# Rescheduling the split-precision down projections: which experts are divided, which engine takes the remainders, and where heads and remainders sit in the expert loop

A Trainium2 kernel in raw Bass, reviewed for correctness before it was run.

## The reference

~~~python
import numpy as np
import jax
import jax.numpy as jnp
def _softmax(x, axis=-1):
    return jax.nn.softmax(x, axis=axis)
def _gelu(x):
    return jax.nn.gelu(x, approximate=True)
def _silu(x):
    return jax.nn.silu(x)
def _sigmoid(x):
    return jax.nn.sigmoid(x)
def _layernorm(x, axis=-1, eps=1e-05):
    m = jnp.mean(x, axis=axis, keepdims=True)
    v = jnp.var(x, axis=axis, keepdims=True)
    return (x - m) / jnp.sqrt(v + eps)
def _scatter_add(tgt, idx, src, axis=0):
    return tgt.at[idx].add(src)
def _segment_sum(src, seg, n):
    return jax.ops.segment_sum(src, seg, n)
kernel_name = 'mk_xattn_ffn_d1_seqx_r8_e49411'
def setup_inputs(seed: int=0):
    np.random.seed(seed)
    _w = jnp.asarray
    def _rec_inputs():
        import jax
        import jax.numpy as jnp
        _rk = jax.random.key(seed)
        x = -0.000125 + 0.9999 * jax.random.normal(jax.random.fold_in(_rk, 1), (8, 256, 128), jnp.float32)
        _lenS = 256 - jax.random.randint(jax.random.fold_in(_rk, 7), (8,), 0, max(1, 256 // 4) + 1, jnp.int32)
        _lenS2 = 256 - jax.random.randint(jax.random.fold_in(_rk, 8), (8,), 0, max(1, 256 // 4) + 1, jnp.int32)
        _ctx_768P = jax.random.normal(jax.random.fold_in(_rk, 11), (8, 16, 96), jnp.float32)
        _ctx_768c = jax.random.dirichlet(jax.random.fold_in(_rk, 511), 0.3 * jnp.ones((16,), jnp.float32), (8, 256))
        _ctx_768t = jnp.einsum('bsk,bkd->bsd', _ctx_768c, _ctx_768P)
        _ctx_768t = _ctx_768t * jax.lax.rsqrt(jnp.mean(jnp.square(_ctx_768t)) + 1e-12) * 0.953939
        ctx_768 = -5.15168e-05 + 0.999825 * (_ctx_768t + 0.3 * jax.random.normal(jax.random.fold_in(_rk, 611), (8, 256, 96), jnp.float32))
        return (x, ctx_768)
    x, ctx_768 = _rec_inputs()
    def _L0_xattn_setup():
        import jax, jax.numpy as jnp
        import numpy as np
        EPS = 1e-05
        key = jax.random.key(seed)
        ks = jax.random.split(key, 6)
        B, Nq, Nk, Dq, Dk = (16, 256, 256, 128, 96)
        s = lambda d: 1.0 / np.sqrt(d)
        return {'q': jax.random.normal(ks[0], (B, Nq, Dq), dtype=jnp.float32), 'k': jax.random.normal(ks[1], (B, Nk, Dk), dtype=jnp.float32), 'Wq': jax.random.normal(ks[2], (Dq, Dq), dtype=jnp.float32) * s(Dq), 'Wk': jax.random.normal(ks[3], (Dq, Dk), dtype=jnp.float32) * s(Dk), 'Wv': jax.random.normal(ks[4], (Dq, Dk), dtype=jnp.float32) * s(Dk), 'Wo': jax.random.normal(ks[5], (Dq, Dq), dtype=jnp.float32) * s(Dq)}
    _L0_xattn_all = _L0_xattn_setup()
    _L0_xattn_in = {k: v for k, v in _L0_xattn_all.items() if k in ('Wq', 'Wk', 'Wv', 'Wo')}
    del _L0_xattn_all
    def _L0_ffn_setup():
        import jax, jax.numpy as jnp
        import numpy as np
        D_MODEL = 128
        FFN = 128
        N_EXPERTS = 8
        N_SHARED = 1
        TOP_K = 2
        B, S = (2, 256)
        def _swiglu(h):
            a, b = jnp.split(h, 2, axis=-1)
            return jax.nn.silu(a) * b
        key = jax.random.key(seed)
        ks = jax.random.split(key, 12)
        sc = 0.02
        return {'x': jax.random.normal(ks[0], (B, S, D_MODEL), dtype=jnp.float32), 'gate_w': jax.random.normal(ks[1], (D_MODEL, N_EXPERTS), dtype=jnp.float32) * sc, 'gate_b': jnp.zeros((N_EXPERTS,), dtype=jnp.float32), 'sw1': jax.random.normal(ks[2], (N_SHARED, D_MODEL, 2 * FFN), dtype=jnp.float32) * sc, 'sb1': jnp.zeros((N_SHARED, 2 * FFN), dtype=jnp.float32), 'sw2': jax.random.normal(ks[3], (N_SHARED, FFN, D_MODEL), dtype=jnp.float32) * sc, 'sb2': jnp.zeros((N_SHARED, D_MODEL), dtype=jnp.float32), 'rw1': jax.random.normal(ks[4], (N_EXPERTS, D_MODEL, 2 * FFN), dtype=jnp.float32) * sc, 'rb1': jnp.zeros((N_EXPERTS, 2 * FFN), dtype=jnp.float32), 'rw2': jax.random.normal(ks[5], (N_EXPERTS, FFN, D_MODEL), dtype=jnp.float32) * sc, 'rb2': jnp.zeros((N_EXPERTS, D_MODEL), dtype=jnp.float32)}
    _L0_ffn_all = _L0_ffn_setup()
    _L0_ffn_in = {k: v for k, v in _L0_ffn_all.items() if k in ('gate_w', 'gate_b', 'sw1', 'sb1', 'sw2', 'sb2', 'rw1', 'rb1', 'rw2', 'rb2')}
    del _L0_ffn_all
    return {'x': x, 'ctx_768': ctx_768, 'L0_xattn_Wq': _L0_xattn_in['Wq'], 'L0_xattn_Wk': _L0_xattn_in['Wk'], 'L0_xattn_Wv': _L0_xattn_in['Wv'], 'L0_xattn_Wo': _L0_xattn_in['Wo'], 'L0_ffn_gate_w': _L0_ffn_in['gate_w'], 'L0_ffn_gate_b': _L0_ffn_in['gate_b'], 'L0_ffn_sw1': _L0_ffn_in['sw1'], 'L0_ffn_sb1': _L0_ffn_in['sb1'], 'L0_ffn_sw2': _L0_ffn_in['sw2'], 'L0_ffn_sb2': _L0_ffn_in['sb2'], 'L0_ffn_rw1': _L0_ffn_in['rw1'], 'L0_ffn_rb1': _L0_ffn_in['rb1'], 'L0_ffn_rw2': _L0_ffn_in['rw2'], 'L0_ffn_rb2': _L0_ffn_in['rb2']}
def reference(x, ctx_768, L0_xattn_Wq, L0_xattn_Wk, L0_xattn_Wv, L0_xattn_Wo, L0_ffn_gate_w, L0_ffn_gate_b, L0_ffn_sw1, L0_ffn_sb1, L0_ffn_sw2, L0_ffn_sb2, L0_ffn_rw1, L0_ffn_rb1, L0_ffn_rw2, L0_ffn_rb2):
    import jax
    import jax.numpy as jnp
    def _L0_xattn_ref(q, k, Wq, Wk, Wv, Wo):
        import jax, jax.numpy as jnp
        import numpy as np
        EPS = 1e-05
        query = q @ Wq.T
        key_p = k @ Wk.T
        value = k @ Wv.T
        sim = jnp.einsum('bqd,bkd->bqk', query, key_p)
        mean = jnp.mean(sim, axis=(1, 2), keepdims=True)
        var = jnp.var(sim, axis=(1, 2), keepdims=True)
        sim = (sim - mean) * jax.lax.rsqrt(var + EPS)
        attn = jax.nn.softmax(sim, axis=-1)
        out = jnp.einsum('bqk,bkd->bqd', attn, value)
        return out @ Wo.T
    def _L0_ffn_ref(x, gate_w, gate_b, sw1, sb1, sw2, sb2, rw1, rb1, rw2, rb2):
        import jax, jax.numpy as jnp
        import numpy as np
        D_MODEL = 128
        FFN = 128
        N_EXPERTS = 8
        N_SHARED = 1
        TOP_K = 2
        B, S = (2, 256)
        def _swiglu(h):
            a, b = jnp.split(h, 2, axis=-1)
            return jax.nn.silu(a) * b
        hs = jnp.einsum('bsd,ndf->nbsf', x, sw1) + sb1[:, None, None, :]
        shared_out = jnp.einsum('nbsf,nfd->bsd', _swiglu(hs), sw2) + sb2.sum(0)
        probs = jax.nn.softmax(x @ gate_w + gate_b, axis=-1)
        topk_probs, topk_idx = jax.lax.top_k(probs, TOP_K)
        cw = jnp.sum(jax.nn.one_hot(topk_idx, N_EXPERTS, dtype=x.dtype) * topk_probs[..., None], axis=2)
        hr = jnp.einsum('bsd,edf->ebsf', x, rw1) + rb1[:, None, None, :]
        out_e = jnp.einsum('ebsf,efd->ebsd', _swiglu(hr), rw2) + rb2[:, None, None, :]
        routed_out = jnp.einsum('ebsd,bse->bsd', out_e, cw)
        return shared_out + routed_out
    x = x + _L0_xattn_ref(_layernorm(x, axis=-1), ctx_768, L0_xattn_Wq, L0_xattn_Wk, L0_xattn_Wv, L0_xattn_Wo)
    x = x + _L0_ffn_ref(_layernorm(x, axis=-1), L0_ffn_gate_w, L0_ffn_gate_b, L0_ffn_sw1, L0_ffn_sb1, L0_ffn_sw2, L0_ffn_sb2, L0_ffn_rw1, L0_ffn_rb1, L0_ffn_rw2, L0_ffn_rb2)
    return x
_drawn_inputs = setup_inputs
def setup_inputs(seed=0):
    import zlib
    import numpy as np
    out = dict(_drawn_inputs(seed))
    spreads = {'L0_ffn_gate_b': (0.0, 0.561),
     'L0_ffn_sb1': (0.0, 0.8),
     'L0_ffn_sb2': (0.0, 0.381),
     'L0_ffn_rb1': (0.0, 0.8),
     'L0_ffn_rb2': (0.0, 0.365)}
    factors = {'L0_ffn_gate_w': 3.262,
     'L0_ffn_sw1': 8.0,
     'L0_ffn_sw2': 8.0,
     'L0_ffn_rw1': 8.0,
     'L0_ffn_rw2': 8.0}
    for name, (base, spread) in spreads.items():
        noise = np.random.default_rng([zlib.crc32(name.encode()), seed]).standard_normal(out[name].shape)
        drawn = base * np.exp(spread * noise) if base else spread * noise
        out[name] = jnp.asarray(drawn.astype(out[name].dtype))
    for name, factor in factors.items():
        out[name] = (out[name] * factor).astype(out[name].dtype)
    return out
~~~

## The kernel before

This version passed the check below.

Parts that the change does not touch are left out, as marked.

~~~python
from contextlib import ExitStack
import concourse.bass as bass
from concourse import mybir
F32 = mybir.dt.float32
F32R = mybir.dt.float32r
ALU = mybir.AluOpType
ACT = mybir.ActivationFunctionType
X = mybir.AxisListType.X
P = 128
EPS = 1e-5
TINY = 2.0 ** -125
def xattn_moe_kernel(nc, x, ctx, wq, wk, wv, wo, gate_w, gate_b, sw1, sb1, sw2, sb2, rw1, rb1, rw2, rb2, out):
    B, S, D = x.shape
    DC = ctx.shape[2]
    E = rw1.shape[0]
    NX = E + 1
    FF = rw2.shape[1]
    IB = S // P
    CB = 2
    TC = CB * IB
    N = TC * P
    C = B // CB
    HEAD_ROWS, REST_ROWS, ROWS_END = 64, 96, 112
    BY_PRODUCT = 2
    assert D == P and FF == P and N == 512 and NX % 3 == 0
    with ExitStack() as stack:
        def sb(name, shape, dt=F32):
            return stack.enter_context(nc.sbuf_tensor(name, shape, dt))
        def sem(name):
            return stack.enter_context(nc.semaphore(name))
        bank = [stack.enter_context(nc.psum_tensor(f"bank{i}", [P, 512], F32)) for i in range(8)]
# ... lines 32 to 95 left out
        cw_dram = nc.dram_tensor("cw_dram", [C, E, N], F32).ap()
# ... lines 97 to 133 left out
            return slice(TC * c, TC * (c + 1))
        def per_token(v, shape):
            return v.unsqueeze(2).broadcast_to(shape)
        CW_B, OUT_B, PROB, LATE = bank[3], bank[4], bank[5:7], bank[7]
        TOKENS = LATE
        TILE_BANKS = [LATE, *PROB, OUT_B]
        FOUR_BANKS_FROM, TOKENS_AT = 4, 7
        def hid(n, half):
            if n < FOUR_BANKS_FROM:
                return bank[(2 * n + half) % 3]
            return bank[((3, 0), (2, 1))[half][(n - FOUR_BANKS_FROM) % 2]]
        def early(c):
            return bank[3:5] if c == 1 else PROB
        def values(c):
            return bank[2 - c] if c <= 1 else PROB[0]
        def groups(c):
            return [[0], [1]] if c == 0 else [[0, 1]]
        def upto(c, g):
            return g + 1 if c == 0 else c + CB
        def upto_batch(c, j):
            return j + 1 if c == 0 else c + CB
        def done(c):
            return c + CB
        def batch_tiles(js):
            return range(IB * js[0], IB * (js[-1] + 1))
        def batch_cols(js):
            return slice(S * js[0], S * (js[-1] + 1))
        def u_groups(c):
            return [[0], [1]] if c <= 1 else [[0, 1]]
        def u_count(c, j):
            return CB * c + j + 1 if c <= 1 else c + CB + 1
        def u_bank(c, g):
            return bank[2] if c <= 1 and g == 1 else early(c)[1]
        def late(c, g):
            return bank[2] if c == 0 and g == 1 else LATE
        def average(c):
            return bank[0] if c == 1 else LATE
        GROUPS = [(0, 1), (1, 3), (3, 6), (6, NX)]
        CW_GROUPS = [(0, 1), (1, 2), (2, 4), (4, E)]
        def by_product(c, e):
            return c == 0 and 1 <= e <= BY_PRODUCT
        def arrivals(c, g):
            return c + 1 if CW_GROUPS[g][0] >= BY_PRODUCT else c
        def cw_group(e):
            return next(g for g, (lo, hi) in enumerate(CW_GROUPS) if lo <= e - 1 < hi)
        def group_of(e):
            return next(g for g, (lo, hi) in enumerate(GROUPS) if lo <= e < hi)
        def w1_parts(g):
            lo, hi = GROUPS[g]
            return w1_head[:, lo:hi, :], w1_rest[:, lo:hi, :], w1_sb[:, lo:hi, :]
        PE_AT = {'transpose_inputs': [-4, 1], 'project_u': [-4, 2], 'project_v': [-4, 2], 'scores': [-3, 1], 'scores_average': [-1, 4], 'attend': [3, 4], 'transpose_x2': [6, 4], 'router': [7, 4], 'transpose_cw': [10, 4], 'transpose_prob': [1, 4]}
        ACT_AT = {'input_copies': [-4, 1], 'u_copies': [-4, 1], 'v_copies': [-4, 1], 'exponentials': [0, 2], 'normalise': [5, 1], 'prob_copies': [2, 2], 'x2_heads': [7, 0], 'router_exp': [9, 1], 'cw_copy': [10, 1]}
        DVE_AT = {'first_statistics': [-8, 0], 'statistics_0': [-4, 2], 'x2_rests': [7, 0], 'statistics_1': [-2, 0], 'variance': [-1, 1], 'scale': [-1, 2], 'residual': [3, 2], 'second_shift': [4, 2], 'router_logits': [8, 0], 'router_select': [8, 2], 'router_weights': [9, 0]}
        POOL_AT = {'first_rstd': [-9, 1], 'scores_rstd': [-1, 1], 'second_rstd': [4, 0]}
        OPENING = {("exponentials", 1), ("transpose_prob", 1), ("prob_copies", 1), ("router_exp", 0),
                   ("transpose_inputs", 2), ("input_copies", 2), ("project_u", 2), ("u_copies", 2),
                   ("router_weights", 0), ("first_statistics", 2), ("project_v", 2), ("v_copies", 2),
                   ("transpose_cw", 0), ("cw_copy", 0), ("attend", 1)}
        EARLIER = 2
        def slot_of(c, slot):
            if c == 0:
                return slot - NX
            n = (c - 1) * NX + slot - EARLIER
            return max(n, 0) if c >= 2 else n
        def due(table, n, place):
            return [(piece, c) for piece, (slot, where) in table.items() for c in range(C)
                    if where == place and slot_of(c, slot) == n and (piece, c) not in OPENING]
        def parts(n):
            return [(0, slice(0, N))] if n < NX * C - 1 else [(h, slice(h * N // 2, (h + 1) * N // 2)) for h in range(2)]
        def out_parts(c):
            return parts(NX * (c + 1) - 1)
        LAST = NX * C - 1
        STRAIGHT = 2
        UNREAD = 6
        DOWN_BEHIND, CLOSE_FROM = 3, NX * (C - 1) + 1
        DIVIDED_OF = [(8,), (0, 1, 2, 7, 8), (0, 7, 8), range(NX - STRAIGHT)]
        DIVIDED = [n for n in range(NX * C) if n % NX in DIVIDED_OF[n // NX]]
        BY_POOL = [n for n in DIVIDED if n < NX * (C - 1) and n % NX != NX - 2]
        BY_DVE = [n for n in DIVIDED if n not in BY_POOL]
        def parts_slot(m):
            return m + 2 if m < NX * (C - 1) else m + 1
        def heads_in(n, ahead):
            return [m for m in DIVIDED if parts_slot(m) == n and ahead == (m < NX * (C - 1))]
        def pool_rests_in(n):
            return [m for m in BY_POOL if parts_slot(m) == n]
        def dve_rests_in(n):
            return [m for m in BY_DVE if parts_slot(m) == n]
        def weighted(n):
            c, e = n // NX, n % NX
            return E * c + e - c
        def in_bank(n):
            return FOUR_BANKS_FROM <= n < LAST and n % NX >= (1 if n < NX else 2)
        def downs_in(n):
            return [m for m in range(n - DOWN_BEHIND, n - 1) if m >= 0 and m == n - (2 if m >= CLOSE_FROM else DOWN_BEHIND)]
        W2_GROUPS = [(0, 5), (5, NX)]
        def divided(n):
            return DIVIDED.index(n) + 1
        block = stack.enter_context(nc.Block())
        @block.sync
        def _(sp):
            def load_x(c):
                sp.dma_start(x_sb[:, tiles(c), :].rearrange("p (b i) d -> p b i d", i=IB),
                             x_dram[:, CB * c:CB * (c + 1)]).then_inc(x_in[c], 16)
            def load_ctx(c):
                sp.dma_start(ctx_sb[:, tiles(c), :].rearrange("p (b i) d -> p b i d", i=IB),
                             ctx_dram[:, CB * c:CB * (c + 1)]).then_inc(ctx_in[c], 16)
            load_ctx(0)
            load_x(0)
            load_x(1)
            load_ctx(1)
            sp.dma_start(gate_w_sb[:, :], gate_w).then_inc(gate_in, 16)
            sp.dma_start(w1_sb[:, 0, :], sw1[0]).then_inc(sw1_in, 16)
            sp.dma_start(b1_rows[0:1, :], sb1).then_inc(small_in, 16)
            sp.dma_start(b1_rows[1:NX, :], rb1).then_inc(small_in, 16)
            sp.dma_start(w1_sb[:, 1:NX, :], rw1.rearrange("e d f -> d e f")).then_inc(rw1_in, 16)
            load_ctx(2)
            load_x(2)
            sp.dma_start(gate_b_sb[:, :], gate_b.partition_broadcast(P)).then_inc(small_in, 16)
            sp.dma_start(w2_sb[:, 0, :], sw2[0]).then_inc(w2_in, 16)
            sp.dma_start(w2_sb[:, 1:NX, :], rw2.rearrange("e f d -> f e d")).then_inc(w2_in, 16)
            sp.wait_ge(consts_ready, 1)
            for at in (HEAD_ROWS, HEAD_ROWS + E, REST_ROWS, REST_ROWS + E):
                sp.dma_start(b2_rows[at:at + E, :], rb2).then_inc(b2_in, 16)
            sp.dma_start(sb2_col[:, :], sb2.rearrange("a d -> d a")).then_inc(b2_in, 16)
            load_x(3)
            load_ctx(3)
            def spread_weights(c):
                sp.wait_ge(cwrow_sb, c + 1)
                sp.dma_start(cw_dram[c], cw_rows[:, c % 2, :]).then_inc(cw_out, 16)
                sp.wait_ge(cw_out, 16 * (c + 1))
                for g, (lo, hi) in enumerate(CW_GROUPS):
                    if arrivals(c, g) == 0:
                        continue
                    if arrivals(c, g) >= 2:
                        if hi == 1:
                            sp.wait_ge(act_sb, NX * (c - 1) + 2)
                        else:
                            sp.wait_ge(scaled_sb, E * (c - 1) + hi - (c - 1))
                    sp.dma_start(cw_all[:, lo:hi, :], cw_dram[c, lo:hi].partition_broadcast(P)).then_inc(cw_in[g], 16)
            spread_weights(0)
            for c in range(C):
                if c + 1 < C:
                    spread_weights(c + 1)
                if len(out_parts(c)) == 1:
                    sp.wait_ge(final_sb, c + 1)
                    sp.dma_start(out_dram[c], x1[:, tiles(c), :].rearrange("p (b i) d -> p b (i d)", i=IB)).then_inc(stored, 16)
                else:
                    for h in range(CB):
                        t = TC * c + IB * h
                        sp.wait_ge(final_sb, c + IB * (h + 1))
                        sp.dma_start(out_dram[c, :, h], x1[:, t:t + IB, :].rearrange("p i d -> p (i d)")).then_inc(stored, 16)
            sp.wait_ge(stored, 16 * (C + 1))
        @block.gpsimd
        def _(pool):
            order = [0]
            def wait_own(ins):
                order[0] += 1
                ins.then_inc(pool_order, 1)
                pool.wait_ge(pool_order, order[0])
            def first_rstd(c):
                pool.wait_ge(ln_var[0], c + 1)
                if c >= 2:
# ... lines 296 to 371 left out
        def _(scalar):
# ... lines 373 to 447 left out
            def w2_heads(g):
                lo, hi = W2_GROUPS[g]
                scalar.wait_ge(w2_in, 32)
                copy(w2_head[:, lo:hi, :], w2_sb[:, lo:hi, :]).then_inc(w2_head_sb, 1)
            def act_heads(n):
                scalar.wait_ge(act_sb, n + 1)
                scalar.wait_ge(y_ps, n - 2)
                copy(act_head[:, n % 3, :], act[:, n % 4, :]).then_inc(act_head_sb, 1)
            def expert_silu(c, e):
                n, k = NX * c + e, e % 3
                scalar.wait_ge(a_ps, n + 1)
                if n >= 3:
                    scalar.wait_ge(act_sb, n - 2)
                for _, cols in parts(n):
                    silu_out = hid(n, 0)[:, cols] if in_bank(n) else silu[:, k, cols]
                    scalar.activation(silu_out, hid(n, 0)[:, cols], ACT.Silu, bias=b1_cols[:, 0, e:e + 1]).then_inc(silu_sb, 1)
            def out_bias(c):
                scalar.wait_ge(y_ps, NX * (c + 1) - (STRAIGHT if c == C - 1 else 0))
                if c >= 1:
                    scalar.wait_ge(tok_ps, c)
                for _, cols in out_parts(c):
                    scalar.activation(out_t[:, cols], OUT_B[:, cols], ACT.Identity, bias=sb2_col[:, :]).then_inc(outt_sb, 1)
            for dst, src in ((wk_sb, wk), (wq_sb, wq)):
                scalar.dma_start(dst[:, :], src).then_inc(qk_in, 16)
            scalar.dma_start(wo_sb[:, :], wo).then_inc(wo_in, 16)
            scalar.dma_start(wv_sb[:, :], wv).then_inc(wv_in, 16)
            ctx_copy(0)
            x_copy(0)
            u_copy(0)
            scalar.wait_ge(setup_ps, 1)
            copy(wo_t[:, :], bank[0][:, 0:D]).then_inc(setup_sb, 1)
            scalar.wait_ge(gate_in, 16)
            copy(gate_parts[:, 0, :], gate_w_sb[:, :]).then_inc(gate_head_sb, 1)
            scalar.wait_ge(sw1_in, 16)
            w1_heads(0)
            scalar.wait_ge(setup_ps, 2)
            copy(vo_w[:, :], bank[0][0:DC, D:2 * D]).then_inc(setup_sb, 1)
            ctx_copy(1)
            v_copy(0)
            x_copy(1)
            u_copy(1)
            exponentials(0)
            prob_copy(0)
            prob_copy(1)
            scalar.wait_ge(rw1_in, 16)
            w1_heads(1)
            w1_heads(2)
            x_copy(2)
            scalar.wait_ge(small_in, 16 * 3)
            scalar.wait_ge(setup_ps, 3)
            scalar.wait_ge(simavg_ps, 2)
            copy(b1_cols[:, :, :].rearrange("p h e -> p (h e)"), bank[0][:, N - 2 * NX:N]).then_inc(setup_sb, 1)
            ctx_copy(2)
            first_chunk_normalise(range(0, IB))
            v_copy(1)
            x2_heads(0, 0)
            v_copy(2)
            x2_heads(0, 1)
            u_copy(2)
            exponentials(1)
            router_exp(0)
            expert_silu(0, 0)
            expert_silu(0, 1)
            cw_copy(0)
            prob_copy(2)
            prob_copy(3)
            scalar.wait_ge(b2_in, 16 * 5)
            copy(b2_parts[:, :], b2_rows[:, :]).then_inc(b2_head_sb, 1)
            def input_copies(c):
                ctx_copy(c)
                x_copy(c)
            def prob_copies(c):
                for j in range(CB):
                    prob_copy(CB * c + j)
            pieces = {"input_copies": input_copies, "u_copies": u_copy, "v_copies": v_copy, "exponentials": exponentials,
                      "prob_copies": prob_copies, "x2_heads": lambda c: x2_heads(c, 0),
                      "normalise": lambda c: normalise(c, 0), "router_exp": router_exp, "cw_copy": cw_copy}
            for n in range(NX * C):
                c, e = n // NX, n % NX
                if e == DOWN_BEHIND and c >= 1:
                    out_bias(c - 1)
                for piece, k in due(ACT_AT, n, 0):
                    pieces[piece](k)
                for m in heads_in(n, True):
                    act_heads(m)
                if n >= 2:
                    expert_silu(c, e)
                for m in heads_in(n, False):
                    act_heads(m)
                if n == 2:
                    w1_heads(3)
                for piece, k in due(ACT_AT, n, 1):
                    pieces[piece](k)
                for piece, k in due(ACT_AT, n, 2):
                    pieces[piece](k)
                if n == 2:
                    w2_heads(0)
                    w2_heads(1)
            out_bias(C - 1)
        @block.vector
        def _(dve):
            order = [0]
            def own(ins):
                order[0] += 1
                return ins.then_inc(dve_order, 1)
            def wait_own():
                dve.wait_ge(dve_order, order[0])
            def center_qk():
                dve.wait_ge(qk_ps, 1)
                own(dve.tensor_reduce(qk_sum[:, :], bank[1][0:DC, 0:D], X, ALU.add))
                wait_own()
                dve.tensor_scalar(qk_t[:, :], bank[1][0:DC, 0:D], float(D), qk_sum[:, :], ALU.mult, ALU.subtract).then_inc(qk_ready, 1)
            def ln_moments(which, c, src, ts):
                for i in ts:
                    own(dve.bn_stats(ln_stats[:, which, i, :], src[:, TC * c + i, :]))
            def ln_variance(which, c, ts):
                wait_own()
                for i in ts:
                    own(dve.bn_aggr(ln_mv[:, which, i, :], ln_stats[:, which, i, :]))
                wait_own()
                if which == 0 and c >= 2:
                    dve.wait_ge(ln_r[0], c - 1)
                elif which == 1 and c >= 1:
                    dve.wait_ge(ln_r[1], done(c - 1))
                t = slice(ts[0], ts[-1] + 1)
                dve.tensor_scalar(ln_veps[:, which if which == 1 else 2 * (c % 2), t], ln_mv[:, which, t, 1], EPS, None, ALU.add).then_inc(ln_var[which], 1)
            def second_shift(c, g):
                ts = batch_tiles(groups(c)[g])
                t = slice(ts[0], ts[-1] + 1)
                dve.wait_ge(ln_r[1], upto(c, g))
                if c >= 1:
                    dve.wait_ge(xn_ready, done(c - 1))
                dve.scalar_tensor_tensor(ln_shift[:, t], ln_mv[:, 1, t, 0], -1.0, ln_rstd[:, t], ALU.mult, ALU.mult).then_inc(shift_sb, 1)
            def scores_statistics(m):
                j = m % CB
                scores = early(m // CB)[j]
                dve.wait_ge(sim_ps, m + 1)
                if m >= CB:
                    dve.wait_ge(negmax_sb, m // CB)
                for i in range(IB):
                    own(dve.bn_stats(sim_stats[:, IB * j + i].rearrange("p h k -> p (h k)"), scores[:, i * S:(i + 1) * S]))
            def scores_maxima(m):
                j = m % CB
                own(dve.tensor_reduce(row_max[:, IB * j:IB * (j + 1)],
                                      early(m // CB)[j][:, :].rearrange("p (i k) -> p i k", i=IB), X, ALU.max))
            def scores_moments(c):
                wait_own()
                own(dve.tensor_tensor(sim_sq[:, :, :], sim_stats[:, :, :, 1], sim_stats[:, :, :, 1], ALU.mult))
                wait_own()
                own(dve.scalar_tensor_tensor(sim_ex2[:, :, :], sim_stats[:, :, :, 2], 2.0 / S, sim_sq[:, :, :], ALU.mult, ALU.add))
                dve.wait_ge(ln_r[0], c + 1)
                own(dve.tensor_tensor(sim_mom[:, 0], sim_stats[:, :, :, 1],
                                      row_powers[:, c % 2, 0, :].unsqueeze(2).broadcast_to([P, TC, 2]), ALU.mult))
                wait_own()
                dve.tensor_tensor(sim_mom[:, 1], sim_ex2[:, :, :],
                                  row_powers[:, c % 2, 1, :].unsqueeze(2).broadcast_to([P, TC, 2]), ALU.mult).then_inc(simstat_sb, 1)
            def scores_variance(c):
                dve.wait_ge(simavg_ps, c + 1)
                if c == 1:
                    dve.wait_ge(setup_sb, 3)
                dve.tensor_reduce(sim_avg[:, :, :].rearrange("p k j -> p (k j)"),
                                  average(c)[:, 0:4 * TC].rearrange("p (g r) -> p g r", r=2 * IB), X, ALU.add).then_inc(simavg_sb, 1)
                dve.wait_ge(simavg_sb, c + 1)
                own(dve.tensor_tensor(sim_avg_sq[:, :], sim_avg[:, 0, :], sim_avg[:, 0, :], ALU.mult))
                wait_own()
                dve.scalar_tensor_tensor(sim_veps[:, :], sim_avg[:, 1, :], EPS, sim_avg_sq[:, :],
                                         ALU.add, ALU.subtract).then_inc(simvar_sb, 1)
            def scores_scale(c):
                dve.wait_ge(simr_sb, c + 1)
                if c >= 1:
                    dve.wait_ge(prob_sb, CB * c)
# ... lines 619 to 667 left out
            def router_weights(c):
# ... lines 669 to 687 left out
                dve.tensor_tensor(rests, whole.unsqueeze(2).broadcast_to(twice), heads, ALU.subtract).then_inc(cw_sb, 1)
            def first_expert_gate(c, between):
                n = NX * c + 1
                k = n % 3
                dve.wait_ge(silu_sb, n + 1)
                dve.wait_ge(b_ps, n + 1)
                dve.scalar_tensor_tensor(hid(n, 1)[:, :], hid(n, 1)[:, :], b1_cols[:, 1, 1:2], silu[:, k, :], ALU.add, ALU.mult).then_inc(raw_act_sb, 1)
                between()
                dve.wait_ge(y_ps, n - 3)
                dve.wait_ge(cw_in[cw_group(1)], 16 * arrivals(c, cw_group(1)))
                dve.wait_ge(raw_act_sb, c)
                dve.tensor_tensor(act[:, n % 4, :], hid(n, 1)[:, :], cw_all[:, 0, :], ALU.mult).then_inc(act_sb, 1)
            def expert_gate(c, e, between):
                n, k = NX * c + e, e % 3
                for h, cols in parts(n):
# ... lines 703 to 706 left out
                    elif e >= 1:
                        dve.wait_ge(cw_in[cw_group(e)], 16 * arrivals(c, cw_group(e)))
                        dve.tensor_tensor(silu[:, k, cols], hid(n, 0)[:, cols] if in_bank(n) else silu[:, k, cols], cw_all[:, e - 1, cols], ALU.mult).then_inc(scaled_sb, 1)
                between()
                for h, cols in parts(n):
                    if e >= 1:
# ... lines 713 to 722 left out
                rows = x1[:, tiles(c), :].rearrange("p t d -> p (t d)")
                if c < C - 1:
                    dve.wait_ge(tok_ps, c + 1)
                    dve.tensor_tensor(rows[:, :], TOKENS[:, :], rows[:, :], ALU.add).then_inc(final_sb, 1)
                else:
                    for i in range(TC):
                        dve.wait_ge(tok_ps, c + 1 + i)
                        t = TC * c + i
                        dve.tensor_tensor(x1[:, t, :], TILE_BANKS[i][:, 0:D], x1[:, t, :], ALU.add).then_inc(final_sb, 1)
            def first_statistics(c):
                dve.wait_ge(x_in[c], 16)
                ln_moments(0, c, x_sb, range(TC))
                ln_variance(0, c, range(TC))
            dve.wait_ge(ident_ready, 1)
            dve.wait_ge(pick_clear, 1)
            used, shape = slice(HEAD_ROWS, HEAD_ROWS + 2 * E), [2 * E, BY_PRODUCT, P]
            dve.tensor_tensor(pick[used, :, :], ident[used, HEAD_ROWS:HEAD_ROWS + BY_PRODUCT].unsqueeze(2).broadcast_to(shape),
                              ident[used, HEAD_ROWS + E:HEAD_ROWS + E + BY_PRODUCT].unsqueeze(2).broadcast_to(shape), ALU.add).then_inc(pick_ready, 1)
            center_qk()
            first_statistics(0)
            first_statistics(1)
            scores_statistics(0)
            scores_statistics(1)
            scores_moments(0)
            scores_maxima(0)
            scores_variance(0)
            scores_maxima(1)
            scores_scale(0)
            scores_statistics(2)
            scores_statistics(3)
            scores_moments(1)
            scores_maxima(2)
            residual(0, 0)
            second_statistics(0, 0)
            residual(0, 1)
            second_shift(0, 0)
            second_statistics(0, 1)
            scores_variance(1)
            dve.wait_ge(ln_r[1], 2)
            dve.wait_ge(xn_ready, 1)
            for i in range(IB, TC):
                last = dve.tensor_scalar(xn[:, i, :], x1[:, i, :], ln_mv[:, 1, i, 0:1], ln_rstd[:, i:i + 1], ALU.subtract, ALU.mult)
            last.then_inc(xn_ready, 1)
            x2_rests(0, 0)
            scores_maxima(3)
            scores_scale(1)
            x2_rests(0, 1)
            dve.wait_ge(consts_ready, 1 + E)
            router_logits(0)
            router_select(0)
            router_weights(0)
            dve.wait_ge(setup_sb, 3)
            def attention_output(c):
                residual(c, 0)
                second_statistics(c, 0)
            def statistics_0(c):
                scores_statistics(CB * c)
                scores_maxima(CB * c)
            def statistics_1(c):
                scores_statistics(CB * c + 1)
                scores_moments(c)
                scores_maxima(CB * c + 1)
            pieces = {"first_statistics": first_statistics, "statistics_0": statistics_0, "statistics_1": statistics_1,
                      "variance": scores_variance, "scale": scores_scale, "residual": attention_output,
                      "second_shift": lambda c: second_shift(c, 0), "x2_rests": lambda c: x2_rests(c, 0),
                      "router_logits": router_logits, "router_select": router_select, "router_weights": router_weights}
            def run(n, place):
                for piece, c in due(DVE_AT, n, place):
                    pieces[piece](c)
            for n in range(NX * C):
                c, e = n // NX, n % NX
                if e == TOKENS_AT and c >= 1:
                    final(c - 1)
                run(n, 0)
                def between():
                    for m in dve_rests_in(n):
                        act_rests(m)
                    run(n, 1)
                if e == 1 and c >= 1:
                    first_expert_gate(c, between)
                else:
                    expert_gate(c, e, between)
                if n == 0:
                    first_statistics(2)
                run(n, 2)
            final(C - 1)
        @block.tensor
        def _(pe):
            def mm(dst, lhs, rhs, start=True, stop=True):
                return pe.matmul(dst, lhs, rhs, start=start, stop=stop, skip_group_check=True)
            def transpose_x(c):
                pe.wait_ge(x_in[c], 16)
                if c >= 2:
                    pe.wait_ge(probt_sb, 1 if c == 2 else CB * c - 1)
                for i in range(TC):
                    last = pe.transpose(early(c)[0][:, i * P:(i + 1) * P], x_sb[:, TC * c + i, :], ident[:, :])
                last.then_inc(xt_ps, 1)
            def transpose_ctx(c):
                pe.wait_ge(ctx_in[c], 16)
                if c >= 2:
                    pe.wait_ge(probt_sb, CB if c == 2 else CB * c)
                for i in range(TC):
                    last = pe.transpose(early(c)[1][0:DC, i * P:(i + 1) * P], ctx_sb[:, TC * c + i, :], ident[:, :])
                last.then_inc(ctxt_ps, 1)
            def project_u(c):
                pe.wait_ge(ctxt_sb, c + 1)
                if c == 1:
                    pe.wait_ge(v_ready, 1)
                for g, js in enumerate(u_groups(c)):
                    mm(u_bank(c, g)[:, batch_cols(js)], qk_t[:, :], ctx_t[:, c % 2, batch_cols(js)]).then_inc(u_ps, 1)
            def project_v(c):
                pe.wait_ge(ctxt_sb, c + 1)
                if c >= 2:
                    pe.wait_ge(xt_sb, c + 1)
                    pe.wait_ge(probt_sb, 1 if c == 2 else CB * c - 1)
                for i in range(TC):
                    last = mm(values(c)[:, i * D:(i + 1) * D], ctx_t[:, c % 2, i * P:(i + 1) * P], vo_w[:, :])
                last.then_inc(v_ps, 1)
            def batch_scores(c, j):
                pe.wait_ge(u_ready, u_count(c, j))
                for i in range(IB):
                    q = (IB * j + i) * P
                    last = mm(early(c)[j][:, i * S:(i + 1) * S], x_t[:, c % 2, q:q + P], u_sb[:, c % 2, j * S:(j + 1) * S])
                last.then_inc(sim_ps, 1)
            def scores(c):
                pe.wait_ge(xt_sb, c + 1)
                if c >= 2:
                    pe.wait_ge(v_ready, c + 1)
                    pe.wait_ge(probt_sb, CB * c)
                for j in range(CB):
                    batch_scores(c, j)
            def scores_average(c):
                pe.wait_ge(simstat_sb, c + 1)
                if c == 0:
                    pe.wait_ge(consts_ready, 2)
                elif c == 1:
                    pe.wait_ge(setup_sb, 2)
                else:
                    pe.wait_ge(lg_sb, c)
                mm(average(c)[:, 0:4 * TC], mean_of_partitions[:, :], sim_mom[:, :, :, :].rearrange("p k t h -> p (k t h)")).then_inc(simavg_ps, 1)
            def transpose_batch_prob(c, j):
                pe.wait_ge(prob_sb, CB * c + j + 1)
                for k in range(IB):
                    for i in range(IB):
                        last = pe.transpose(PROB[j][:, k * S + i * P:k * S + (i + 1) * P],
                                            prob[:, j, i, k * P:(k + 1) * P], ident[:, :])
                last.then_inc(probt_ps, 1)
            def transpose_prob(c):
                for j in range(CB):
                    transpose_batch_prob(c, j)
            def attend_group(c, g):
# ... lines 874 to 912 left out
            def hidden(c, e, half):
# ... lines 914 to 916 left out
                if n < FOUR_BANKS_FROM:
                    if half == 0 and n >= 2:
                        pe.wait_ge(act_sb, n - 1)
                    if half == 1 and n >= 1:
                        pe.wait_ge(silu_sb, n)
                elif half == 0:
# ... lines 923 to 928 left out
                else:
                    pe.wait_ge(act_sb, n - 1)
                mm(dst[:, :], w1_head[:, e, cols], x2_head[:, c, :], True, False)
                mm(dst[:, :], w1_head[:, e, cols], x2_rest[:, c, :], False, False)
                mm(dst[:, :], w1_rest[:, e, cols], x2_head[:, c, :], False, True).then_inc((a_ps, b_ps)[half], 1)
            def spread_cw(e):
                if e == 1:
# ... lines 936 to 941 left out
            def down(n):
                c, e, k = n // NX, n % NX, n % 3
                if e == 0 and c >= 1:
                    pe.wait_ge(outt_sb, c)
                if e == 1:
                    if c == 0:
                        pe.wait_ge(b2_ready, 1)
                    pe.wait_ge(cwt_sb, c + 1)
                    mm(OUT_B[:, :], b2_parts[:, :], cw_t[:, :], False, False)
                if n == 0:
                    pe.wait_ge(w2_in, 32)
                first, final = e == 0, n in (NX * (c + 1) - 1, LAST - STRAIGHT)
                if n in DIVIDED:
                    pe.wait_ge(w2_rest_sb, len(W2_GROUPS))
                    if n in BY_POOL:
                        pe.wait_ge(pool_rest_sb, 2 * (BY_POOL.index(n) + 1))
                    else:
                        pe.wait_ge(act_rest_sb, BY_DVE.index(n) + 1)
                    mm(OUT_B[:, :], w2_head[:, e, :], act_head[:, k, :], first, False)
                    mm(OUT_B[:, :], w2_rest[:, e, :], act_head[:, k, :], False, False)
                    mm(OUT_B[:, :], w2_head[:, e, :], act_rest[:, k, :], False, final).then_inc(y_ps, 1)
                else:
                    pe.wait_ge(act_sb, n + 1)
                    mm(OUT_B[:, :], w2_sb[:, e, :], act[:, n % 4, :], first, final).then_inc(y_ps, 1)
            def to_tokens(c):
                pe.wait_ge(lg_sb, min(c + 3, C))
# ... lines 968 to 972 left out
                for h, cols in out_parts(c):
                    pe.wait_ge(outt_sb, c + 1 + h)
                    for i in range(cols.start // P, cols.stop // P):
# ... lines 976 to 978 left out
                        else:
                            last = pe.matmul(TILE_BANKS[i][:, 0:D], out_t[:, tile], ident[:, :], start=True, stop=False,
                                             is_transpose=True, skip_group_check=True)
                    if c < C - 1:
                        last.then_inc(tok_ps, 1)
            def straight_down(n):
                for h, cols in out_parts(C - 1):
                    pe.wait_ge(act_sb, n + 1 + (h if n == LAST else 0))
                    for i in range(cols.start // P, cols.stop // P):
                        tile = slice(i * P, (i + 1) * P)
                        last = mm(TILE_BANKS[i][:, 0:D], act[:, n % 4, tile], w2_sb[:, n % NX, :], False, n == LAST)
                        if n == LAST:
                            last.then_inc(tok_ps, 1)
# ... lines 992 to 1048 left out
            for n in range(NX * C):
# ... lines 1050 to 1062 left out
                if n == 0:
                    pe.wait_ge(u_ready, u_count(2, 1))
                    pe.wait_ge(v_ready, 3)
                    transpose_prob(1)
                if e == TOKENS_AT and c >= 1:
                    to_tokens(c - 1)
                run(n, 2)
                if e >= 2 and by_product(c, e):
                    spread_cw(e)
                run(n, 3)
                if n < LAST:
                    for m in downs_in(n):
                        down(m)
                if e == 1 and by_product(c, e):
                    spread_cw(e)
                run(n, 4)
# ... lines 1079 to 1081 left out
_INS = ['x', 'ctx_768', 'L0_xattn_Wq', 'L0_xattn_Wk', 'L0_xattn_Wv', 'L0_xattn_Wo', 'L0_ffn_gate_w', 'L0_ffn_gate_b',
        'L0_ffn_sw1', 'L0_ffn_sb1', 'L0_ffn_sw2', 'L0_ffn_sb2', 'L0_ffn_rw1', 'L0_ffn_rb1', 'L0_ffn_rw2', 'L0_ffn_rb2']
_OUTS = [((8, 256, 128), 'float32')]
def kernel(**inputs):
# ... lines 1086 to 1088 left out
    from concourse.bass_utils import run_bass_kernel_spmd as _run
    nc = _bacc.Bacc("TRN2", target_bir_lowering=False, num_devices=1)
    arrays, args = {}, []
    for name in _INS:
        a = _np.ascontiguousarray(inputs[name])
        arrays[f"in_{name}_dram"] = a
        args.append(nc.dram_tensor(f"in_{name}_dram", a.shape, _mybir.dt.from_np(a.dtype), kind="ExternalInput").ap())
    for i, (shape, dtype) in enumerate(_OUTS):
        dt = _mybir.dt.from_np(_np.dtype(dtype))
        args.append(nc.dram_tensor(f"out_{i}_dram", shape, dt, kind="ExternalOutput").ap())
# ... lines 1099 to 1103 left out
~~~

## The change

The change divides more expert activations into a rounded head and a remainder, so that more down projections run as three fast products instead of one full fp32 product. GpSimd takes only the remainders of experts 3 and 4 in the first three chunks, and VectorE takes all the others. Each divided step now has a slot from `parts_slot` and a place inside that slot from `parts_place`: before the silu, after it, or at the end. ScalarE heads and VectorE remainders are issued by asking for the steps of a given slot and place.

~~~diff
--- before.py
+++ after.py
@@ -205,20 +205,24 @@
         LAST = NX * C - 1
         STRAIGHT = 2
         UNREAD = 6
         DOWN_BEHIND, CLOSE_FROM = 3, NX * (C - 1) + 1
-        DIVIDED_OF = [(8,), (0, 1, 2, 7, 8), (0, 7, 8), range(NX - STRAIGHT)]
+        DIVIDED_OF = [(4, 8), (0, 1, 2, 3, 4, 7, 8), (0, 3, 4, 7, 8), range(NX - STRAIGHT)]
         DIVIDED = [n for n in range(NX * C) if n % NX in DIVIDED_OF[n // NX]]
-        BY_POOL = [n for n in DIVIDED if n < NX * (C - 1) and n % NX != NX - 2]
+        BY_POOL = [n for n in DIVIDED if n < NX * (C - 1) and n % NX in (3, 4)]
         BY_DVE = [n for n in DIVIDED if n not in BY_POOL]
         def parts_slot(m):
-            return m + 2 if m < NX * (C - 1) else m + 1
-        def heads_in(n, ahead):
-            return [m for m in DIVIDED if parts_slot(m) == n and ahead == (m < NX * (C - 1))]
+            return m + 1 if m >= CLOSE_FROM or m % NX in (0, 2) else m + 2
+        def parts_place(m):
+            if m >= CLOSE_FROM:
+                return "between"
+            return {3: "first", 4: "first", 7: "first", 2: "last"}.get(m % NX, "between")
+        def heads_in(n, places):
+            return [m for m in DIVIDED if parts_slot(m) == n and parts_place(m) in places]
         def pool_rests_in(n):
             return [m for m in BY_POOL if parts_slot(m) == n]
-        def dve_rests_in(n):
-            return [m for m in BY_DVE if parts_slot(m) == n]
+        def dve_rests_in(n, places):
+            return [m for m in BY_DVE if parts_slot(m) == n and parts_place(m) in places]
         def weighted(n):
             c, e = n // NX, n % NX
             return E * c + e - c
         def in_bank(n):
@@ -527,20 +531,22 @@
                 if e == DOWN_BEHIND and c >= 1:
                     out_bias(c - 1)
                 for piece, k in due(ACT_AT, n, 0):
                     pieces[piece](k)
-                for m in heads_in(n, True):
+                for m in heads_in(n, ("first",)):
                     act_heads(m)
                 if n >= 2:
                     expert_silu(c, e)
-                for m in heads_in(n, False):
+                for m in heads_in(n, ("between",)):
                     act_heads(m)
                 if n == 2:
                     w1_heads(3)
                 for piece, k in due(ACT_AT, n, 1):
                     pieces[piece](k)
                 for piece, k in due(ACT_AT, n, 2):
                     pieces[piece](k)
+                for m in heads_in(n, ("last",)):
+                    act_heads(m)
                 if n == 2:
                     w2_heads(0)
                     w2_heads(1)
             out_bias(C - 1)
@@ -794,9 +800,9 @@
                 if e == TOKENS_AT and c >= 1:
                     final(c - 1)
                 run(n, 0)
                 def between():
-                    for m in dve_rests_in(n):
+                    for m in dve_rests_in(n, ("first", "between")):
                         act_rests(m)
                     run(n, 1)
                 if e == 1 and c >= 1:
                     first_expert_gate(c, between)
~~~

## The check

The check is the build for the chip, then a run in the instruction-level simulator with its race detector on. The run must end, and the outputs must be finite and agree with the reference within bounds. The ways it can end:

A. it passes
B. a data race: two accesses to the same memory (SBUF, PSUM or DRAM) that nothing orders, a PSUM bank conflict among them
C. a semaphore race: a wait that different increments can meet, or an increment or clear that is not ordered with a wait and can change what the wait sees
D. deadlock or hang: instructions wait on each other for ever, whether the build finds the cycle, the simulator stops, or the run times out
E. NaN or inf turns up in an output or on the way
F. wrong values: finite, but they differ from the reference by more than the check allows
G. a read of memory that was never written or still holds another tile's data, or an access out of bounds
H. the build refuses the kernel: no space, an operand or instruction that the hardware rules do not allow, or a check of the builder such as low-precision accumulation
I. the chip stops the program with an error

## The review, before the run

With NX = 9 and C = 4, steps run 0..35 and CLOSE_FROM = 28.

**New lists**
- DIVIDED is 4, 8, 9, 10, 11, 12, 13, 16, 17, 18, 21, 22, 25, 26, 27..33.
- BY_POOL is 4, 12, 13, 21, 22.
- BY_DVE is 8, 9, 10, 11, 16, 17, 18, 25, 26, 27..33, which is 16 steps.

**ScalarE heads**
- The slots are 4→6, 8→10, 9→10, 10→12, 11→12, 12→14, 13→15, 16→18, 17→19, 18→19, 21→23, 22→24, 25→27, 26→28, 27→28, then m+1.
- The loop asks for "first", "between" and "last", so every divided step gets its head.
- Issue order is ascending, so `act_head_sb` counts agree with `divided(n)`. Step 11 is the only "last" step. Step 20 is not divided, and step 29 is caught by `m >= CLOSE_FROM`.

**Buffer reuse**
- `act_head[:, n % 3, :]` is rewritten after `scalar.wait_ge(y_ps, n - 2)`, so down(n-3) has finished. This is safe.
- `act[:, n % 4, :]` is held by down(n). The gate shown waits `y_ps >= n - 3`, so reuse is ordered.

**Early waits on the new schedule**
- act_heads(9) in slot 10 needs act_sb 10 and y_ps 7. down(6) is in PE slot 9, so this is met.
- act_heads(11) at the end of slot 12 needs y_ps 9, which is down(8) in PE slot 11. down(8) needs the first VectorE remainder, issued in slot 10. This is met.
- out_bias(0) in slot 12 also needs y_ps 9, and down(9) follows in PE slot 12. There is no cycle.
- down(4) in PE slot 7 now needs `w2_rest_sb` earlier than before. The producer is in omitted lines. Its input heads come from ScalarE slot 2, so the timing looks reachable but is not proved.

**VectorE remainders: the place that deserves the least trust**
- The only call is `for m in dve_rests_in(n, ("first", "between")):`. It filters with `parts_place(m) in places`.
- For m = 11, 11 % 9 = 2, so `parts_place` returns "last". VectorE has no call that asks for "last". The diff adds none, and an untouched line could not pass the new second argument.
- Step 11 is in BY_DVE and not in BY_POOL, so GpSimd does not produce it either. act_rests(11) is never emitted.

**Counts on `act_rest_sb`**
- Sixteen steps are counted by `BY_DVE.index(n) + 1`, but only fifteen remainders are issued.
- down(11) runs in PE slot 14, since downs_in(14) = [11]. It waits for `act_rest_sb >= 4`.
- Before it, VectorE issues remainders 8 and 9 in slot 10 and 10 in slot 12, so the semaphore stands at 3. The next one is step 16, in slot 18.
- Step 16 cannot come first. Its head waits `y_ps >= 14`, which needs down(13), queued on TensorE behind down(11). At the stall y_ps is 11.
- The expert pipeline also starves, because later hidden products are behind the same wait on TensorE.
- Even with different timing, down(33) asks for 16 and the total is 15.

The stall is a closed ring: TensorE waits for VectorE's fourth remainder, that needs ScalarE's head of step 16, and that needs TensorE's later downs. This is the unsatisfiable set of semaphore waits that the Trainium skill's "Debugging Trainium Hangs" page lists first among kernel-level causes. Stale remainders are not consumed first, because the count never reaches 4.

**Other classes**
- Shapes, dtypes and PSUM banks are unchanged. The accumulation flags in `down` still start at e == 0 and close at the chunk's last step, or at `LAST - STRAIGHT` in the last chunk.
- `act_rest_sb` appears to be incremented by VectorE alone, so no mixed-source wait is visible.
- A race on `act_rest` slots shared by GpSimd and VectorE would need a missing wait in omitted lines. The earlier version already mixed the two engines there.

Chances: A 2%, B 2%, C 1%, D 92%, E 0%, F 1%, G 1%, H 1%, I 0%.

Forecast: D

## The result

The version deadlocked.

~~~text
DeadlockException: Deadlock detected!
simulate(): machine quiescent with 14 timeline(s) still parked — deadlock:
  core 0 I-1704: parked on DeviceAcquire { device: Engine { engine: PE, component: WAIT_STAGE }, role: OTHER, parts: DeviceParts { mask: 65535, mode: 0 } }
  core 0 I-1704: parked on SemWait { wait: SyncWait { sync_type: semaphore, id: 194, ant_name: Some("act_rest_sb"), wait_mode: sem_ge_imm, wait_value: Some(4), wait_reg: None }, receive_overhead_ns: 29 }
  core 0 I-1705: parked on DeviceAcquire { device: Engine { engine: PE, component: WAIT_STAGE }, role: OTHER, parts: DeviceParts { mask: 65535, mode: 0 } }
  core 0 I-1706: parked on DeviceAcquire { device: Engine { engine: PE, component: WAIT_STAGE }, role: OTHER, parts: DeviceParts { mask: 65535, mode: 0 } }
  core 0 I-1708: parked on DeviceAcquire { device: Engine { engine: PE, component: WAIT_STAGE }, role: OTHER, parts: DeviceParts { mask: 65535, mode: 0 } }
  core 0 I-205: parked on SemWait { wait: SyncWait { sync_type: semaphore, id: 159, ant_name: Some("simvar_sb"), wait_mode: sem_ge_imm, wait_value: Some(4), wait_reg: None }, receive_overhead_ns: 8 }
  core 0 I-425: parked on SemWait { wait: SyncWait { sync_type: semaphore, id: 185, ant_name: Some("a_ps"), wait_mode: sem_ge_imm, wait_value: Some(16), wait_reg: None }, receive_overhead_ns: 4 }
  core 0 I-89: parked on SemWait { wait: SyncWait { sync_type: semaphore, id: 199, ant_name: Some("final_sb"), wait_mode: sem_ge_imm, wait_value: Some(1), wait_reg: None }, receive_overhead_ns: 0 }
  core 0 I-987: parked on SemWait { wait: SyncWait { sync_type: semaphore, id: 170, ant_name: Some("lg_ps"), wait_mode: sem_ge_imm, wait_value: Some(3), wait_reg: None }, receive_overhead_ns: 7 }
  core 0 I-989: parked on DeviceAcquire { device: Engine { engine: DVE, component: WAIT_STAGE }, role: OTHER, parts: DeviceParts { mask: 65535, mode: 0 } }
  core 0 I-991: parked on DeviceAcquire { device: Engine { engine: DVE, component: WAIT_STAGE }, role: OTHER, parts: DeviceParts { mask: 65535, mode: 0 } }
  core 0 I-993: parked on DeviceAcquire { device: Engine { engine: DVE, component: WAIT_STAGE }, role: OTHER, parts: DeviceParts { mask: 65535, mode: 0 } }
  Core 0: DVE waits for PE, PE waits for DVE.
  Core 0: DVE is stuck at I-987 (TensorTensor, kernel.py:656): lg_ps (Sem170) is 2 and must be >= 3. PE I-1716 (Matmult, kernel.py:818) would add 1, but comes 11 instructions after I-1704, where PE is stuck; 1 more instruction would add to it.
[cut]
~~~

## The repair

A later version passed the same check. Against the failing version:

~~~diff
--- before.py
+++ after.py
@@ -802,18 +802,20 @@
                 run(n, 0)
                 def between():
                     for m in dve_rests_in(n, ("first", "between")):
                         act_rests(m)
                     run(n, 1)
                 if e == 1 and c >= 1:
                     first_expert_gate(c, between)
                 else:
                     expert_gate(c, e, between)
+                for m in dve_rests_in(n, ("last",)):
+                    act_rests(m)
                 if n == 0:
                     first_statistics(2)
                 run(n, 2)
             final(C - 1)
         @block.tensor
         def _(pe):
             def mm(dst, lhs, rhs, start=True, stop=True):
                 return pe.matmul(dst, lhs, rhs, start=start, stop=stop, skip_group_check=True)
             def transpose_x(c):
~~~

## Why

**The fault.** `act_rests(11)` is never issued on any engine. Three changed lines combine to drop it.
- `BY_POOL = [... n % NX in (3, 4)]` moves step 11 (11 % 9 = 2) from GpSimd to VectorE. In the earlier version the test was `n % NX != NX - 2`, and step 11 was GpSimd's.
- `parts_place` gives residue 2 the place `"last"`. Step 11 is the only divided step below CLOSE_FROM = 28 with that residue.
- `dve_rests_in(n, ("first", "between"))` is VectorE's only request, so a step placed `"last"` is filtered out. ScalarE did gain a `("last",)` loop, so the head of step 11 is made, but its remainder is not.

**The count.** `BY_DVE` begins 8, 9, 10, 11, and `down(11)` waits for `BY_DVE.index(n) + 1` = 4 on `act_rest_sb`. By `parts_slot`, VectorE issues remainders 8 and 9 in slot 10 and 10 in slot 12. The next is 16, in slot 18. The semaphore therefore stops at 3. This is the printed wait at I-1704: `act_rest_sb`, value 4. Among the waits on `act_rest_sb` in `down`, only step 11 asks for 4.

**Code order and the ring.**
- TensorE, slot 14: first `downs_in(14)` = [11], then `run(14, 4)`, which holds router(2), since `slot_of(2, 7)` = 9 + 7 - 2 = 14.
- VectorE: remainders 8, 9 and 10, then slot 15 with router_logits(2) in place 0 (`slot_of(2, 8)` = 15), and only in slot 18 the next remainder.

TensorE waits in `down(11)` for a fourth remainder. VectorE waits at I-987 for `lg_ps` >= 3, and the message puts the matmul that would supply it 11 instructions behind I-1704. Each engine is held in front of what the other needs. Even without that ring, only 15 remainders exist against the 16 that `down(33)` requires.

**The other waiters follow from it.**
- `a_ps` >= 16 fits `expert_silu` for step 15, whose product TensorE has not finished.
- `simvar_sb` >= 4 fits GpSimd waiting for scores_variance(3), which is VectorE slot 15, place 1, after the stuck place.
- `final_sb` >= 1 is SyncE's first store, and `final(0)` is in VectorE slot 16.

**The repair.** The two added lines, `for m in dve_rests_in(n, ("last",)):` and `act_rests(m)`, issue remainder 11 in VectorE slot 12, after the gate and before `run(12, 2)`. The semaphore then reaches 4 ahead of VectorE's slot 15, and the sixteen waits have sixteen producers. This cures the fault, because the missing remainder is computed.

Lowering the wait instead would have let `down(11)` read `act_rest[:, 2, :]`, since 11 % 3 = 2. Step 8 was the slot's last divided user. The product would then use step 8's remainder in place of step 11's, a wrong value; whether the error would exceed the check's bounds was not run.

The repaired version keeps `DIVIDED_OF`, `BY_POOL`, `parts_slot`, `parts_place` and the ScalarE loops as they were, and it passed. None of them needed undoing.

**Not settled.** The bodies of `act_rests` and `router_logits` and some TensorE lines are left out, and the message is cut. The names given to the stuck instructions rest on wait values and slot arithmetic. Whether adding `"last"` to the tuple in `between` would also work is not run.

## On a chip

A chip would hang too: the program holds no instruction that raises `act_rest_sb` to 4 before TensorE and VectorE block each other, whatever the timing. This rests on the code, and the Trainium skill's page "Debugging Trainium Hangs" lists unsatisfiable semaphore waits as a cause of kernel hangs. Nothing was run on a chip.

## The review in hindsight

The review was right. The deciding step was to take each value `parts_place` can return and look for a caller: "VectorE has no call that asks for "last"". It then confirmed that GpSimd does not make the remainder of step 11 either, and counted `act_rest_sb` to 3 against the 4 that `down(11)` needs. The tool printed exactly that wait.

The ring it closed with, "that needs ScalarE's head of step 16", is a true dependency, but it is not the nearest one: VectorE never gets that far. It stops in slot 15 on `lg_ps` >= 3, because router(2) is issued in TensorE slot 14 after `downs_in(14)`. `slot_of(2, 8)` = 15, with the order of `run(n, 4)` and `downs_in` in the TensorE loop, would have pointed to the nearer ring, though the `lg_ps` wait itself stands in omitted lines. The remark that later hidden products starve behind the same wait agrees with the parked `a_ps` >= 16. The omission does not change the letter.

## What to carry to other kernels

When a schedule gains a place or class label, list every value the label function can return and check, engine by engine, that some loop asks for it. A filter that nobody calls with one value can drop work without any error at build, as it did here. Where a wait's target comes from an index in a list, count the producers actually issued against the length of that list, especially when the change moves items from one engine to another.
